# A change to a kernel

A Trainium2 kernel in raw Bass. Each change is traced through the code before it is run; then its result is given, and at the end why.

## The inputs

From the reference program:

~~~python
kernel_name = 'mk_decoder_preln_d1_seqx_r4_e43b97'
~~~

The reference program's inputs, by name, type and shape:

~~~text
x: float32 [16, 112, 512]
ctx_2048: float32 [16, 375, 512]
mask_BxS2_ik0: int32 [16, 375]
L0_attn_Wq: float32 [512, 512]
L0_attn_Wk: float32 [512, 512]
L0_attn_Wv: float32 [512, 512]
L0_attn_Wo: float32 [512, 512]
L0_attn_Wdown: float32 [32, 32]
L0_attn_Wup: float32 [32, 32]
L0_xattn_Wq: float32 [512, 512]
L0_xattn_bq: float32 [512]
L0_xattn_Wk: float32 [512, 512]
L0_xattn_bk: float32 [512]
L0_xattn_Wv: float32 [512, 512]
L0_xattn_bv: float32 [512]
L0_xattn_Wo: float32 [512, 512]
L0_xattn_bo: float32 [512]
L0_xattn_ln_gamma: float32 [512]
L0_xattn_ln_beta: float32 [512]
L0_xattn_residual_scale: float32 []
L0_ffn_W1: float32 [2048, 512]
L0_ffn_W2: float32 [512, 2048]
L0_ffn_W3: float32 [2048, 512]
~~~

## The kernel

This version passes the check below. Parts that the changes do not touch are left out, as marked.

~~~python
from contextlib import ExitStack
import concourse.bass as bass
from concourse import mybir
F32 = mybir.dt.float32
F32R = mybir.dt.float32r
I32 = mybir.dt.int32
ALU = mybir.AluOpType
ACT = mybir.ActivationFunctionType
AX_X = mybir.AxisListType.X
B, T, D = 16, 112, 512
S = 375
H, DH = 16, 32
F = 2048
P = 128
KC = D // P
HQ = P // DH
PAIRS = B // 2
PT = 2 * T
QT = HQ * T
KT = 3
KP = S // KT
SE = S + 1
EPS = 1e-5
SCALE = float(DH) ** -0.5
CLIP = 50.0
# ... lines 26 to 28 left out
HC = 256
# ... lines 30 to 32 left out
FGROUPS = [(0, 512), (512, 512), (1024, 512), (1536, 256)]
# ... lines 34 to 41 left out
def f32(ap):
    return ap.bitcast(F32)
class Memory:
    def __init__(self, nc, scope):
        self.nc, self.scope = nc, scope
    def sb(self, name, shape, dt=F32):
        return self.scope.enter_context(self.nc.sbuf_tensor(name, shape, dt))
    def ps(self, name, shape, dt=F32):
# ... lines 50 to 129 stand in the diff
        m = Memory(nc, scope)
        x = m.sb("x", [T, B * D])
# ... lines 132 to 137 left out
        xt = [m.sb(f"xt_{n}", [P, KC, PT], F32R) for n in ("hi", "lo")]
        k = [m.sb(f"k_{n}", [P, KC, PT], F32R) for n in ("hi", "lo")]
        kbd = [m.sb(f"kbd_{n}", [P, KC, 2, HQ, T], F32R) for n in ("hi", "lo")]
        q = [m.sb(f"q_{n}", [P, KC, PT], F32R) for n in ("hi", "lo")]
        v = m.sb("v", [T, 2, D])
        mx = m.sb("mx", [T, 2, 8])
        bias = m.sb("bias", [T, 2, 8])
        e = m.sb("e", [T, 2, 8, T])
        total = m.sb("total", [T, 2, 8])
        rtotal = m.sb("rtotal", [T, 2, 8])
# ... lines 148 to 162 stand in the diff
            return x[:, bass.ds((2 * i + j) * D, D)]
        block = scope.enter_context(nc.Block())
        @block.sync
        def _(sp):
            def load(i, j):
                at = bass.ds(held(sp, (2 * i + j) * D), D)
                if not isinstance(i, int):
                    sp.wait_ge(x_in[j], 16 * i)
                sp.dma_start(x[:, at], dram["x"][:, at]).then_inc(x_in[j], 16)
            def fly_load(i):
                at = bass.ds(held(sp, i * B), B)
                if not isinstance(i, int):
                    sp.wait_ge(s["fly_out"], 16 * i)
                sp.dma_start(fly[:, 0], dram["w2"][:, at, :]).then_inc(s["fly_in"], 16)
            def fly_store(i):
                at = bass.ds(held(sp, i * B), B)
                sp.wait_ge(s["fly_step"], 8 * i + 8)
                sp.dma_start(dram["w2_fly"][:, at, :], fly[:, 0]).then_inc(s["fly_out"], 16)
            def store(i, j):
                at, done = bass.ds(held(sp, (2 * i + j) * D), D), held(sp, 2 * i + j + 1)
                sp.wait_ge(s["x1_done"], done)
# ... lines 184 to 195 stand in the diff
            store(0, 1)
            with sp.Fori(2, PAIRS) as i:
                fly_store(i - 1)
# ... lines 199 to 205 stand in the diff
            for j in range(2):
                sp.wait_ge(x1_out[j], 16 * PAIRS)
        @block.gpsimd
        def _(pool):
            def layernorm(i):
                for j in range(2):
                    pool.wait_ge(s["aggr_done"], 2 * i + j + 1)
                    pool.tensor_tensor(veps[:, j], mv[:, j, 1:2], consts["eps"][0:T], ALU.add).then_inc(s["veps_done"], 1)
                    pool.wait_ge(s["veps_done"], 2 * i + j + 1)
                    pool.tensor_tensor(rstd[:, j], veps[:, j], consts["minus_half"][0:T], ALU.pow).then_inc(s["rstd_done"], 1)
# ... lines 216 to 219 left out
            def fly_stage(i, n):
                a, b = n % 2, (n + 1) % 2
                st = 1 << n
                src = fly[:, a].rearrange("p (g two s) c -> p two g s c", two=2, s=st)
                dst = fly[:, b].rearrange("p (g two s) c -> p two g s c", two=2, s=st)
                if n == 0:
                    pool.wait_ge(s["fly_in"], 16 * i + 16)
                else:
                    pool.wait_ge(s["fly_step"], 8 * i + 2 * n)
                pool.tensor_tensor(dst[:, 0], src[:, 0], src[:, 1], ALU.add).then_inc(s["fly_step"], 1)
                pool.tensor_tensor(dst[:, 1], src[:, 0], src[:, 1], ALU.subtract).then_inc(s["fly_step"], 1)
            def step(i, last):
                for u in range(UNITS):
                    normalise(i, u)
                    if u == 2 and not last:
# ... lines 235 to 241 stand in the diff
            step(PAIRS - 2, True)
            step(PAIRS - 1, True)
        @block.tensor
        def _(pe):
            def transpose_x(i, j):
                pe.wait_ge(s["xn_done"], 2 * i + j + 1)
# ... lines 248 to 258 left out
            def project(i, name, weights, half):
                if name == "q":
                    pe.wait_ge(s["k_lo_done"], 2 * i + half + 1)
                elif half == 0:
                    pe.wait_ge(s["xt_lo_done"], 2 * i + 2)
                for o in range(2):
                    mt = 2 * half + o
                    for c in range(KC):
                        last = three_pass(pe, gen[1 - half][:, o * PT:(o + 1) * PT],
                                          weights[0][:, c, mt * P:(mt + 1) * P], weights[1][:, c, mt * P:(mt + 1) * P],
                                          xt[0][:, c], xt[1][:, c], c == 0, c == KC - 1)
                last.then_inc(s[name + "_ready"], 1)
# ... lines 271 to 311 left out
            def output(i, j):
                pe.wait_ge(s["ot_lo_done"], 4 * i + 2 * j + 2)
                if j == 1 or known(i, PAIRS - 1):
                    pe.wait_ge(s["x1_done"], 2 * i + j)
# ... lines 316 to 320 left out
                last.then_inc(s["y_ready"], 1)
# ... lines 322 to 327 stand in the diff
                project_v(i, 0)
                if not first:
                    attend(i - 1, 3)
                scores(i, 1)
                if not first:
# ... lines 333 to 345 left out
                if more:
                    project(i + 1, "k", w["k"], 1)
                scores(i, 3)
                if more:
                    project(i + 1, "q", w["q"], 0)
                transpose_p(i, 2)
# ... lines 352 to 364 stand in the diff
            transpose_p(PAIRS - 1, 3)
            attend(PAIRS - 1, 3)
            output(PAIRS - 1, 1)
        @block.scalar
        def _(act):
# ... lines 370 to 394 left out
            def x_hi(i, j):
                act.wait_ge(s["xt_ready"], 2 * i + j + 1)
                if not known(i, 0):
                    act.wait_ge(s["v_ready"], 2 * i + j - 1)
                act.activation(xt[0][:, :, j * T:(j + 1) * T], gen[1 - j][:, 0:QT].rearrange("p (c t) -> p c t", c=KC),
                               ACT.Copy).then_inc(s["xt_hi_done"], 1)
            def hi(i, name, dst, half):
                act.wait_ge(s[name + "_ready"], 2 * i + half + 1)
                if not known(i, 0):
# ... lines 404 to 421 stand in the diff
                ot_hi(i, 0)
# ... lines 423 to 431 left out
                if more:
                    hi(i + 1, "q", q, 0)
                exp(i, 3, 1)
                pt_copy(i, 2)
                if more:
# ... lines 437 to 445 stand in the diff
            step(PAIRS - 1, False)
# ... lines 447 to 449 left out
        @block.vector
        def _(dve):
# ... lines 452 to 467 left out
            def x_lo(i, j):
                dve.wait_ge(s["xt_hi_done"], 2 * i + j + 1)
                dve.tensor_tensor(xt[1][:, :, j * T:(j + 1) * T], gen[1 - j][:, 0:QT].rearrange("p (c t) -> p c t", c=KC),
                                  f32(xt[0][:, :, j * T:(j + 1) * T]), ALU.subtract).then_inc(s["xt_lo_done"], 1)
# ... lines 472 to 484 left out
            def maximum(i, u):
                b = u % 2
                src = sc[0:T, 2 * b:2 * b + 2, 0:QT].rearrange("t n (h k) -> t n h k", h=HQ)
# ... lines 488 to 503 left out
            def ot_lo(i, u):
                j, b = u // 2, u % 2
                dve.wait_ge(s["ot_hi_done"], 4 * i + u + 1)
                dve.tensor_tensor(ot[1][:, j, 2 * b:2 * b + 2], av[:, b, 0:2 * T].rearrange("p (n t) -> p n t", n=2),
                                  f32(ot[0][:, j, 2 * b:2 * b + 2]), ALU.subtract).then_inc(s["ot_lo_done"], 1)
# ... lines 509 to 514 stand in the diff
                if not first:
                    ot_lo(i - 1, 2)
                place_k(i, 1, 0)
                if not first:
# ... lines 519 to 523 left out
                v_copy(i, 0)
# ... lines 525 to 530 stand in the diff
                    add_x(i - 1, 1)
                invert_total(i, 1)
                v_copy(i, 1)
                if more:
                    x_lo(i + 1, 0)
# ... lines 536 to 541 stand in the diff
                if more:
                    lo(i + 1, "k", k, 0)
                ot_lo(i, 1)
                if more:
                    lo(i + 1, "k", k, 1)
                maximum(i, 3)
                if more:
                    place_k(i + 1, 0, 0)
                    place_k(i + 1, 0, 1)
                    lo(i + 1, "q", q, 0)
                invert_total(i, 3)
                if more:
                    lo(i + 1, "q", q, 1)
# ... lines 555 to 569 stand in the diff
            step(0, True, True)
            with dve.Fori(1, PAIRS - 2) as i:
# ... lines 572 to 574 left out
            ot_lo(PAIRS - 1, 2)
# ... lines 576 to 639 stand in the diff
        xr = m.sb("xr", [T, 2, D])
# ... lines 641 to 644 left out
        rstd = m.sb("rstd2", [T, 2, 1])
# ... lines 646 to 653 stand in the diff
        esum = m.sb("esum", [KP, 2, QT])
        rz = m.sb("rz", [P, T])
        rzx = m.sb("rzx", [P, QT])
        on = m.sb("on", [P, QT])
        ot = [m.sb(f"ot2_{n}", [P, KC, T], F32R) for n in ("hi", "lo")]
        y = m.sb("y", [T, D])
# ... lines 660 to 675 stand in the diff
            return isinstance(i, int) and i in values
        block = scope.enter_context(nc.Block())
        @block.sync
        def _(sp):
            def context(n):
# ... lines 681 to 687 stand in the diff
                    sp.wait_ge(s["xn_done"], 2 * i)
                sp.dma_start(xa[:].rearrange("t j d -> t (j d)"), dram["x1"][:, at]).then_inc(s["xa_in"], 16)
            def residual(i, j):
                at = bass.ds(held(sp, (2 * i + j) * D), D)
                if not known(i, 0):
                    sp.wait_ge(x2_out[j], 16 * i)
                sp.dma_start(xr[:, j], dram["x1"][:, at]).then_inc(xr_in[j], 16)
            def store(i, j):
                at = bass.ds(held(sp, (2 * i + j) * T), T)
                sp.wait_ge(s["x2_step"], 3 * (2 * i + j) + 3)
                sp.dma_start(dram["x2"][at, :], xr[:, j]).then_inc(x2_out[j], 16)
            def step(i, first, more, more_pairs):
                if not first:
                    store(i - 1, 1)
                    residual(i, 1)
                if more:
                    context(2 * i + 3)
                if more_pairs:
                    pair(i + 2)
                store(i, 0)
                if more:
                    residual(i + 1, 0)
# ... lines 710 to 716 stand in the diff
            residual(0, 1)
            context(2)
            step(0, True, True, True)
            with sp.Fori(1, PAIRS - 2) as i:
# ... lines 721 to 727 left out
        def _(pool):
# ... lines 729 to 731 left out
                    pool.tensor_tensor(veps[:, j], mv[:, j, 1:2], c["eps"][0:T], ALU.add).then_inc(s["veps_done"], 1)
                    pool.wait_ge(s["veps_done"], 2 * i + j + 1)
                    pool.tensor_tensor(rstd[:, j], veps[:, j], c["minus_half"][0:T], ALU.pow).then_inc(s["rstd_done"], 1)
# ... lines 735 to 751 left out
                pool.tensor_tensor(y[:], y[:], c["gamma"][0:T], ALU.mult).then_inc(s["x2_step"], 1)
                pool.wait_ge(s["x2_step"], 3 * n + 1)
                pool.tensor_tensor(y[:], y[:], c["beta"][0:T], ALU.add).then_inc(s["x2_step"], 1)
                pool.wait_ge(s["x2_step"], 3 * n + 2)
                pool.wait_ge(xr_in[j], 16 * i + 16)
                pool.tensor_tensor(xr[:, j], xr[:, j], y[:], ALU.add).then_inc(s["x2_step"], 1)
            def step(i, j, last_pair):
                n = 2 * i + j
                sum_tiles(n, 0)
                sum_tiles(n, 1)
                if not known(n, 0):
                    tail_scale(n - 1)
                if j == 0 and not last_pair:
                    layernorm(i + 1)
                sum_tiles(n, 2)
# ... lines 767 to 773 stand in the diff
                step(i, 0, False)
# ... lines 775 to 780 left out
        def _(pe):
# ... lines 782 to 793 left out
            def transpose_x(i, j):
                pe.wait_ge(s["xn_done"], 2 * i + j + 1)
                for kc in range(KC):
                    last = pe.transpose(gen[j][:, kc * T:(kc + 1) * T], xn[:, j, kc * P:(kc + 1) * P], c["ident"][0:T, 0:T])
                last.then_inc(s["xt_ready"], 1)
# ... lines 799 to 849 left out
            def step(i, j, more, more_pairs):
# ... lines 851 to 894 left out
                if more:
                    pe.wait_ge(s["q_lo_done"], 2 * i + 4) if extra else pe.wait_ge(s["k_lo_done"], 4 * n + 8)
# ... lines 897 to 899 left out
                if more:
# ... lines 901 to 917 stand in the diff
# ... lines 918 to 925 left out
        def _(act):
# ... lines 927 to 938 left out
            def x_hi(i):
                for j in range(2):
                    act.wait_ge(s["xt_ready"], 2 * i + j + 1)
                    act.activation(xt[0][:, :, j * T:(j + 1) * T], gen[j][:, 0:QT].rearrange("p (c t) -> p c t", c=KC),
                                   ACT.Copy).then_inc(s["xt_hi_done"], 1)
# ... lines 944 to 968 left out
            def step(i, j, more, more_pairs, more_context):
# ... lines 970 to 993 left out
                if more:
                    place_q(n + 1, 1 - j, i + j)
                    for kt in range(KT):
                        v_copy(n + 1, 1 - j, kt, kt % 2)
# ... lines 998 to 1008 stand in the diff
# ... lines 1009 to 1011 left out
            with act.Fori(1, PAIRS - 1) as i:
# ... lines 1013 to 1019 left out
        def _(dve):
            def context_lo(n):
                for part, r in enumerate((slice(0, 2), slice(2, KC))):
                    dve.wait_ge(s["c_hi_done"], 2 * n + part + 1)
                    dve.tensor_tensor(ctx[1][:, r, 0:S], craw[:, r], f32(ctx[0][:, r, 0:S]), ALU.subtract).then_inc(s["c_lo_done"], 1)
# ... lines 1025 to 1041 left out
            def x_lo(i):
                for j in range(2):
                    dve.wait_ge(s["xt_hi_done"], 2 * i + j + 1)
                    dve.tensor_tensor(xt[1][:, :, j * T:(j + 1) * T], gen[j][:, 0:QT].rearrange("p (c t) -> p c t", c=KC),
                                      f32(xt[0][:, :, j * T:(j + 1) * T]), ALU.subtract).then_inc(s["xt_lo_done"], 1)
            def k_lo(n, slot, mt, g):
                dve.wait_ge(s["k_hi_done"], 4 * n + mt + 1)
                dve.scalar_tensor_tensor(out=k[slot][1][:, mt], in0=gen[g][:, 0:SE], scalar=c["bk"][:, mt:mt + 1],
                                         in1=f32(k[slot][0][:, mt]), op0=ALU.add, op1=ALU.subtract).then_inc(s["k_lo_done"], 1)
# ... lines 1051 to 1054 left out
                    last = dve.scalar_tensor_tensor(out=q[1][:, mt], in0=gen[g][:, o * PT:(o + 1) * PT], scalar=c["bq"][:, mt:mt + 1],
                                                    in1=f32(q[0][:, mt]), op0=ALU.add, op1=ALU.subtract)
# ... lines 1057 to 1072 left out
                    dve.tensor_scalar(e[:, u % 2, kt], sc[0:KP, r % 4, 0:QT], c["bound"][:, bass.ds(n * KT + kt, 1)],
                                      -CLIP / SCALE, ALU.min, ALU.max).then_inc(s["clip_done"], 1)
# ... lines 1075 to 1078 left out
                dve.tensor_tensor(y[:], gen[1][0:T, :], c["bo_full"][0:T], ALU.add).then_inc(s["y_done"], 1)
# ... lines 1080 to 1086 left out
                dve.tensor_scalar(y[:], y[:], ymv[:, 0:1], ysc[:, 3:4], ALU.subtract, ALU.mult).then_inc(s["d_done"], 1)
# ... lines 1088 to 1100 left out
            def step(i, j, more, more_pairs, more_context):
# ... lines 1102 to 1135 left out
# ... lines 1136 to 1149 stand in the diff
            step(0, 1, True, True, True)
            with dve.Fori(1, PAIRS - 1) as i:
# ... lines 1152 to 1164 left out
        xt = [m.sb(f"xt3_{n}", [P, KC, TOK], F32R) for n in ("hi", "lo")]
# ... lines 1166 to 1171 left out
        raw = [m.sb(f"raw_w{n}", [P, KC, HC]) for n in (1, 3)]
        raw2 = m.sb("raw_w2", [P, HT, D])
        wg = [[[m.sb(f"w{n}_{part}{slot}", [P, KC, HC], F32R) for part in ("hi", "lo")] for n in (1, 3)] for slot in range(2)]
        fly = [m.sb(f"fly_{n}", [P, HT, D], F32R) for n in ("hi", "lo")]
        w2 = [[m.sb(f"w2_{part}{slot}", [P, HT, D], F32R) for part in ("hi", "lo")] for slot in range(2)]
# ... lines 1177 to 1180 left out
        hid = [m.sb(f"hid_{n}", [P, 2, HT, 512], F32R) for n in ("hi", "lo")]
# ... lines 1182 to 1189 left out
        x_in, w_in = (s["x_in0"], s["x_in1"]), (s["w_in0"], s["w_in1"], s["w_in2"])
# ... lines 1191 to 1195 left out
        def known(i, *values):
            return isinstance(i, int) and i in values
        block = scope.enter_context(nc.Block())
# ... lines 1199 to 1235 left out
                    pool.tensor_tensor(veps[:, j], mv[:, j, 1:2], consts["eps"][:], ALU.add).then_inc(s["veps_done"], 1)
                    pool.wait_ge(s["veps_done"], 2 * i + j + 1)
                    pool.tensor_tensor(rstd[:, j], veps[:, j], consts["minus_half"][:], ALU.pow).then_inc(s["rstd_done"], 1)
# ... lines 1239 to 1254 left out
            def transpose_x(i):
                for j in range(2):
                    pe.wait_ge(s["xn_done"], 2 * i + j + 1)
                    if i:
                        pe.wait_ge(s["xt_lo_done"], 2 * i + j - 1)
                    if i == TP - 1:
                        pe.wait_ge(s["y_done"], 3 + j)
                    for kc in range(KC):
                        last = pe.transpose(psy[:, j, kc * P:(kc + 1) * P], xn[:, j, kc * P:(kc + 1) * P], consts["ident"][:])
                    last.then_inc(s["xt_ready"], 1)
# ... lines 1265 to 1299 left out
                        pe.wait_ge(s["xt_lo_done"], 2 * (TP - 2 + tile // 4) + tile % 2 + 1)
# ... lines 1301 to 1330 left out
            def x_hi(i):
                for j in range(2):
                    act.wait_ge(s["xt_ready"], 2 * i + j + 1)
                    act.activation(xt[0][:, :, bass.ds((2 * i + j) * P, P)], psy[:, j].rearrange("p (c t) -> p c t", c=KC),
                                   ACT.Copy).then_inc(s["xt_hi_done"], 1)
            def split_hi(c, slot, parts):
                for n in parts:
                    dst, src = ((wg[slot][0][0], raw[0]), (wg[slot][1][0], raw[1]), (fly[0], raw2))[n]
                    act.wait_ge(w_in[n], 16 * c + 16 if n < 2 else 32 * c + 32)
                    if n == 2 and not known(c, 0):
                        act.wait_ge(s["fly_ready"], HT * c)
                    act.activation(dst[:], src[:], ACT.Copy).then_inc(s["w_hi_done"], 1)
# ... lines 1343 to 1383 left out
                    dve.bn_stats(st[:, j], xtile(2 * i + j)).then_inc(s["stats_done"], 1)
# ... lines 1385 to 1397 left out
            def x_lo(i):
                for j in range(2):
                    dve.wait_ge(s["xt_hi_done"], 2 * i + j + 1)
                    at = bass.ds((2 * i + j) * P, P)
                    dve.tensor_tensor(xt[1][:, :, at], psy[:, j].rearrange("p (c t) -> p c t", c=KC), f32(xt[0][:, :, at]),
                                      ALU.subtract).then_inc(s["xt_lo_done"], 1)
            def split_lo(c, slot, parts):
                for n in parts:
                    dst, src = ((wg[slot][0], raw[0]), (wg[slot][1], raw[1]), (fly, raw2))[n]
                    dve.wait_ge(s["w_hi_done"], 3 * c + n + 1)
                    dve.tensor_tensor(dst[1][:], src[:], f32(dst[0][:]), ALU.subtract).then_inc(s["w_lo_done"], 1)
# ... lines 1409 to 1422 left out
                    dve.wait_ge(s["y_ready"], FT * c + tile + 1)
# ... lines 1424 to 1466 left out
def build(nc, dram):
    with ExitStack() as root:
        sems = Memory(nc, root)
        consts = {"ident": sems.sb("ident", [P, P]), "eps": sems.sb("eps", [P, 1]), "minus_half": sems.sb("minus_half", [P, 1])}
# ... lines 1471 to 1489 stand in the diff
    def stationary(w):
# ... lines 1491 to 1501 left out
    sel = np.zeros((P, KC, DH), np.float32)
    spread = np.zeros((P, KC, P), np.float32)
# ... lines 1504 to 1527 left out
    dram = {n[3:]: nc.dram_tensor(n, a.shape, mybir.dt.from_np(a.dtype), kind="ExternalInput").ap() for n, a in arrays.items()}
# ... lines 1529 to 1535 left out
~~~

## The check

Each version is built for the chip and then run in the instruction-level simulator with its race detector on. The run must end, and the outputs must be finite and agree with the reference within bounds. A version can fail by a data race, a semaphore race, a deadlock, NaN or inf, wrong values, a read of memory that it has not written, or a refusal by the build. The simulator fills memory that was never written with NaN and refuses most reads of bytes that still belong to an earlier tile. The race detector takes semaphore waits and drains, with what follows from them, as order. Queue order serves between TensorE's matmuls and transposes, except in the row-tile case below; on another engine it does not order a compute instruction's write after an earlier compute instruction's read, whatever the distance. It also counts as data races, when nothing orders them, two engines on one PSUM bank and 32-partition quadrant, reads included; two matmuls from different row tiles of one tiling mode into one bank and quadrant; and two Pool instructions in which different Q7 cores both read or both write the same 16 partitions, the cores being counted from each operand's start partition. A wait on an engine's compute instruction covers its earlier compute instructions. Most reads of SBUF or PSUM bytes last written under another tensor's name are refused, padding included.

## Change 1, to the kernel above

~~~diff
--- before.py
+++ after.py
@@ -50,80 +50,7 @@
         return self.scope.enter_context(self.nc.psum_tensor(name, shape, dt))
     def sem(self, name):
         return self.scope.enter_context(self.nc.semaphore(name))
-def build_prep(nc, dram, w, consts, sems):
-    with ExitStack() as scope:
-        m = Memory(nc, scope)
-        wq_nat = m.sb("wq_nat", [P, KC, D])
-        wv_nat = m.sb("wv_nat", [P, KC, D])
-        wk_raw = m.sb("wk_raw", [P, KC * D])
-        wo_raw = m.sb("wo_raw", [P, KC * D])
-        down_bd = m.sb("down_bd", [P, P])
-        up_bd = m.sb("up_bd", [P, P])
-        fold_q = m.sb("fold_q", [P, P])
-        fold_v = m.sb("fold_v", [P, P])
-        ps = m.ps("ps_prep", [P, 8, 512])
-        zeroed, diag_in, wq_in, wv_in, wk_in, wo_in, const_in = (
-            sems.sem(n) for n in ("zeroed", "diag_in", "wq_in", "wv_in", "wk_in", "wo_in", "const_in"))
-        folds_done, folds_copied, q_folded, v_folded, hi_done, prep_done = (
-            sems.sem(n) for n in ("folds_done", "folds_copied", "q_folded", "v_folded", "prep_hi_done", "prep_done"))
-        block = scope.enter_context(nc.Block())
-        @block.sync
-        def _(sp):
-            sp.dma_start(wk_raw[:], dram["wk"].rearrange("p c n -> p (c n)")).then_inc(wk_in, 16)
-            sp.dma_start(wq_nat[:], dram["wq"]).then_inc(wq_in, 16)
-            sp.wait_ge(zeroed, 2)
-            for g in range(HQ):
-                r = slice(DH * g, DH * g + DH)
-                sp.dma_start(down_bd[r, r], dram["wdown_t"]).then_inc(diag_in, 16)
-                sp.dma_start(up_bd[r, r], dram["wup"]).then_inc(diag_in, 16)
-            sp.dma_start(wv_nat[:], dram["wv"]).then_inc(wv_in, 16)
-            sp.dma_start(wo_raw[:], dram["wo"].rearrange("p c n -> p (c n)")).then_inc(wo_in, 16)
-            sp.dma_start(consts["ident"][:], dram["ident"]).then_inc(const_in, 16)
-            sp.wait_ge(const_in, 16)
-        @block.gpsimd
-        def _(pool):
-            pool.memset(down_bd[:], 0.0).then_inc(zeroed, 1)
-            pool.memset(up_bd[:], 0.0).then_inc(zeroed, 1)
-            pool.memset(consts["eps"][:], EPS).then_inc(zeroed, 1)
-            pool.memset(consts["minus_half"][:], -0.5).then_inc(zeroed, 1)
-        @block.tensor
-        def _(pe):
-            pe.wait_ge(diag_in, 16 * 2 * HQ)
-            pe.matmul(ps[:, 0, 0:P], down_bd[:], down_bd[:], start=True, stop=True)
-            pe.matmul(ps[:, 1, 0:P], down_bd[:], up_bd[:], start=True, stop=True).then_inc(folds_done, 1)
-            pe.wait_ge(folds_copied, 2)
-            for nat, fold, base, arrived, done in ((wq_nat, fold_q, 0, wq_in, q_folded),
-                                                   (wv_nat, fold_v, 4, wv_in, v_folded)):
-                pe.wait_ge(arrived, 16)
-                for c in range(KC):
-                    for o in range(KC):
-                        last = pe.matmul(ps[:, base + c, o * P:(o + 1) * P], nat[:, o, c * P:(c + 1) * P],
-                                         fold[:], start=True, stop=True)
-                    last.then_inc(done, 1)
-        @block.scalar
-        def _(act):
-            for n, (raw, arrived, dst) in enumerate(((wk_raw, wk_in, w["k"]), (wo_raw, wo_in, w["o"]))):
-                act.wait_ge(arrived, 16)
-                act.activation(dst[0][:].rearrange("p c n -> p (c n)"), raw[:], ACT.Copy).then_inc(hi_done, 1)
-            for n, (base, done, dst) in enumerate(((0, q_folded, w["q"]), (4, v_folded, w["v"]))):
-                for c in range(KC):
-                    act.wait_ge(done, c + 1)
-                    act.activation(dst[0][:, c, :], ps[:, base + c, :], ACT.Copy).then_inc(hi_done, 1)
-        @block.vector
-        def _(dve):
-            dve.wait_ge(folds_done, 1)
-            dve.tensor_copy(fold_q[:], ps[:, 0, 0:P]).then_inc(folds_copied, 1)
-            dve.tensor_copy(fold_v[:], ps[:, 1, 0:P]).then_inc(folds_copied, 1)
-            for n, (raw, dst) in enumerate(((wk_raw, w["k"]), (wo_raw, w["o"]))):
-                dve.wait_ge(hi_done, n + 1)
-                dve.tensor_tensor(dst[1][:].rearrange("p c n -> p (c n)"), raw[:],
-                                  f32(dst[0][:].rearrange("p c n -> p (c n)")), ALU.subtract).then_inc(prep_done, 1)
-            for n, (base, dst) in enumerate(((0, w["q"]), (4, w["v"]))):
-                for c in range(KC):
-                    dve.wait_ge(hi_done, 2 + n * KC + c + 1)
-                    dve.tensor_tensor(dst[1][:, c, :], ps[:, base + c, :], f32(dst[0][:, c, :]),
-                                      ALU.subtract).then_inc(prep_done, 1)
-def build_self(nc, dram, w, consts, sems):
+def build_self(nc, dram, w, raw, consts, c, sems):
     UNITS = 4
     FLY_STAGES = ((), (0,), (1,), (2, 3))
     with ExitStack() as scope:
@@ -148,15 +75,21 @@
         pt = m.sb("pt", [T, 2, 8, T])
         ot = [m.sb(f"ot_{n}", [P, 2, KC, T], F32R) for n in ("hi", "lo")]
         fly = m.sb("fly", [P, 2, B, BCOL])
+        down_bd = m.sb("down_bd", [P, P])
+        up_bd = m.sb("up_bd", [P, P])
+        fold_q = m.sb("fold_q", [P, P])
+        fold_v = m.sb("fold_v", [P, P])
         gen = [m.ps(f"gen{n}", [P, 512]) for n in range(2)]
         sc = m.ps("sc", [P, 4, 512])
         av = m.ps("av", [P, 2, 512])
         names = ("x_in0 x_in1 stats_done aggr_done veps_done rstd_done xn_done xt_ready xt_hi_done xt_lo_done "
                  "k_ready k_hi_done k_lo_done kbd_done q_ready q_hi_done q_lo_done v_ready v_done "
                  "sc_done mx_done bias_done exp_done rtotal_done norm_done pt_ready pt_done av_done "
-                 "ot_hi_done ot_lo_done y_ready x1_done x1_out0 x1_out1 fly_in fly_step fly_out kbd_zeroed").split()
+                 "ot_hi_done ot_lo_done y_ready x1_done x1_out0 x1_out1 fly_in fly_step fly_out kbd_zeroed "
+                 "zeroed diag_in const_in raw_in0 raw_in1 folds_done folds_copied q_folded v_folded w_hi_done w_lo_done").split()
         s = {n: sems.sem("s_" + n) for n in names}
-        x_in, x1_out = (s["x_in0"], s["x_in1"]), (s["x1_out0"], s["x1_out1"])
+        x_in, x1_out, raw_in = ((s[n + "0"], s[n + "1"]) for n in ("x_in", "x1_out", "raw_in"))
+        K_SPLIT, Q_SPLIT, V_SPLIT, O_SPLIT, XK_SPLIT, XQ_SPLIT, XV_SPLIT = 1, 1 + KC, 1 + 2 * KC, 2 + 2 * KC, 3 + 2 * KC, 4 + 2 * KC, 5 + 2 * KC
         def known(i, *values):
             return isinstance(i, int) and i in values
         def xb(i, j):
@@ -184,12 +117,30 @@
                 if not isinstance(i, int):
                     sp.wait_ge(x1_out[j], 16 * i)
                 sp.dma_start(dram["x1"][:, at], x[:, at]).then_inc(x1_out[j], 16)
+            sp.dma_start(consts["ident"][:], dram["ident"]).then_inc(s["const_in"], 16)
             load(0, 0)
             load(0, 1)
+            sp.dma_start(raw[0][:], dram["wk"]).then_inc(raw_in[0], 16)
+            sp.wait_ge(s["zeroed"], 2)
+            for g in range(HQ):
+                r = slice(DH * g, DH * g + DH)
+                sp.dma_start(down_bd[r, r], dram["wdown_t"]).then_inc(s["diag_in"], 16)
+                sp.dma_start(up_bd[r, r], dram["wup"]).then_inc(s["diag_in"], 16)
+            sp.dma_start(raw[1][:], dram["wq"]).then_inc(raw_in[1], 16)
+            sp.wait_ge(s["w_lo_done"], K_SPLIT)
+            sp.dma_start(raw[0][:], dram["wv"]).then_inc(raw_in[0], 16)
+            load(1, 0)
+            load(1, 1)
+            sp.wait_ge(s["q_folded"], KC)
+            sp.dma_start(raw[1][:], dram["wo"]).then_inc(raw_in[1], 16)
             fly_load(0)
-            with sp.Fori(1, PAIRS) as i:
+            with sp.Fori(2, PAIRS) as i:
                 for j in range(2):
                     load(i, j)
+            sp.wait_ge(s["v_folded"], KC)
+            sp.dma_start(raw[0][:], dram["xk"]).then_inc(raw_in[0], 16)
+            sp.wait_ge(s["w_lo_done"], O_SPLIT)
+            sp.dma_start(raw[1][:], dram["xq"]).then_inc(raw_in[1], 16)
             fly_store(0)
             fly_load(1)
             store(0, 0)
@@ -199,7 +150,13 @@
                 fly_load(i)
                 for j in range(2):
                     store(i - 1, j)
+            sp.wait_ge(s["w_lo_done"], XK_SPLIT)
+            sp.dma_start(raw[0][:], dram["xv"]).then_inc(raw_in[0], 16)
+            sp.wait_ge(s["w_lo_done"], XQ_SPLIT)
+            sp.dma_start(raw[1][:], dram["xo"]).then_inc(c["xo_in"], 16)
             fly_store(PAIRS - 1)
+            sp.wait_ge(s["w_lo_done"], XV_SPLIT)
+            sp.dma_start(raw[0][:, :, 0:S], dram["ctx"][:, 0:KC * S].rearrange("p (c s) -> p c s", c=KC)).then_inc(c["c_in"], 16)
             for j in range(2):
                 store(PAIRS - 1, j)
             sp.wait_ge(s["fly_out"], 16 * PAIRS)
@@ -235,7 +192,14 @@
                         layernorm(i + 2)
                     for n in FLY_STAGES[u]:
                         fly_stage(i, n)
+            pool.memset(down_bd[:], 0.0).then_inc(s["zeroed"], 1)
+            pool.memset(up_bd[:], 0.0).then_inc(s["zeroed"], 1)
+            pool.memset(consts["eps"][:], EPS).then_inc(s["zeroed"], 1)
+            pool.memset(consts["minus_half"][:], -0.5).then_inc(s["zeroed"], 1)
+            pool.wait_ge(s["zeroed"], 4)
             layernorm(0)
+            for n in range(2):
+                pool.memset(f32(kbd[n][:]), 0.0).then_inc(s["kbd_zeroed"], 1)
             layernorm(1)
             with pool.Fori(0, PAIRS - 2) as i:
                 step(i, False)
@@ -322,6 +286,8 @@
             def step(i, more):
                 first = known(i, 0)
                 scores(i, 0)
+                if known(i, 1):
+                    pe.wait_ge(s["w_lo_done"], O_SPLIT)
                 if not first:
                     output(i - 1, 0)
                     transpose_p(i - 1, 3)
@@ -352,13 +318,31 @@
                 if more:
                     project(i + 1, "q", w["q"], 1)
                 attend(i, 2)
+            def fold(nat, mat, arrived, done):
+                pe.wait_ge(*arrived)
+                for c in range(KC):
+                    for o in range(KC):
+                        last = pe.matmul(sc[:, c, o * P:(o + 1) * P], nat[:, o, c * P:(c + 1) * P], mat[:], start=True, stop=True)
+                    last.then_inc(done, 1)
+            pe.wait_ge(s["const_in"], 16)
             for j in range(2):
                 transpose_x(0, j)
-            for name in "kq":
-                for half in range(2):
-                    project(0, name, w[name], half)
+            pe.wait_ge(s["diag_in"], 16 * 2 * HQ)
+            pe.matmul(av[:, 0, 0:P], down_bd[:], down_bd[:], start=True, stop=True)
+            pe.matmul(av[:, 1, 0:P], down_bd[:], up_bd[:], start=True, stop=True).then_inc(s["folds_done"], 1)
+            pe.wait_ge(s["folds_copied"], 2)
+            fold(raw[1], fold_q, (raw_in[1], 16), s["q_folded"])
+            pe.wait_ge(s["w_lo_done"], K_SPLIT)
+            for half in range(2):
+                project(0, "k", w["k"], half)
+            pe.wait_ge(s["w_lo_done"], Q_SPLIT)
+            fold(raw[0], fold_v, (raw_in[0], 32), s["v_folded"])
+            for half in range(2):
+                project(0, "q", w["q"], half)
+            pe.wait_ge(s["w_lo_done"], V_SPLIT)
             step(0, True)
-            with pe.Fori(1, PAIRS - 1) as i:
+            step(1, True)
+            with pe.Fori(2, PAIRS - 1) as i:
                 step(i, True)
             step(PAIRS - 1, False)
             output(PAIRS - 1, 0)
@@ -404,18 +388,33 @@
                     act.wait_ge(s["kbd_done"], 4 * i) if name == "k" else act.wait_ge(s["sc_done"], 4 * i)
                 act.activation(dst[0][:, 2 * half:2 * half + 2], gen[1 - half][:, 0:2 * PT].rearrange("p (o t) -> p o t", o=2),
                                ACT.Copy).then_inc(s[name + "_hi_done"], 1)
+            def split_hi(name, b, loads):
+                act.wait_ge(raw_in[b], 16 * loads)
+                act.activation(w[name][0][:], raw[b][:], ACT.Copy).then_inc(s["w_hi_done"], 1)
+            def folded_hi(name, done):
+                for c in range(KC):
+                    act.wait_ge(done, c + 1)
+                    act.activation(w[name][0][:, c], sc[:, c], ACT.Copy).then_inc(s["w_hi_done"], 1)
             def step(i, more):
                 first = known(i, 0)
                 if not first:
                     ot_hi(i - 1, 2)
                 exp(i, 0, 0)
                 exp(i, 0, 1)
+                if not more:
+                    split_hi("k", 0, 3)
+                    split_hi("q", 1, 3)
                 if not first:
                     pt_copy(i - 1, 3)
                     ot_hi(i - 1, 3)
                 exp(i, 1, 0)
                 exp(i, 1, 1)
                 pt_copy(i, 0)
+                if first:
+                    split_hi("o", 1, 2)
+                if not more:
+                    act.wait_ge(s["v_ready"], 2 * PAIRS)
+                    split_hi("v", 0, 4)
                 if more:
                     x_hi(i + 1, 0)
                     x_hi(i + 1, 1)
@@ -437,9 +436,13 @@
                     hi(i + 1, "q", q, 1)
             for j in range(2):
                 x_hi(0, j)
-            for name, dst in (("k", k), ("q", q)):
-                for half in range(2):
-                    hi(0, name, dst, half)
+            split_hi("k", 0, 1)
+            folded_hi("q", s["q_folded"])
+            for half in range(2):
+                hi(0, "k", k, half)
+            folded_hi("v", s["v_folded"])
+            for half in range(2):
+                hi(0, "q", q, half)
             step(0, True)
             with act.Fori(1, PAIRS - 1) as i:
                 step(i, True)
@@ -509,6 +512,13 @@
             def add_x(i, j):
                 dve.wait_ge(s["y_ready"], 2 * i + j + 1)
                 dve.tensor_tensor(xb(i, j), gen[1][0:T, :], xb(i, j), ALU.add).then_inc(s["x1_done"], 1)
+            def split_lo(name, b, count):
+                dve.wait_ge(s["w_hi_done"], count)
+                dve.tensor_tensor(w[name][1][:], raw[b][:], f32(w[name][0][:]), ALU.subtract).then_inc(s["w_lo_done"], 1)
+            def folded_lo(name, count):
+                for c in range(KC):
+                    dve.wait_ge(s["w_hi_done"], count - KC + c + 1)
+                    dve.tensor_tensor(w[name][1][:, c], sc[:, c], f32(w[name][0][:, c]), ALU.subtract).then_inc(s["w_lo_done"], 1)
             def step(i, more, more_stats):
                 first = known(i, 0)
                 maximum(i, 0)
@@ -525,6 +535,9 @@
                 if not first:
                     ot_lo(i - 1, 3)
                 maximum(i, 1)
+                if not more:
+                    split_lo("k", 0, XK_SPLIT)
+                    split_lo("q", 1, XQ_SPLIT)
                 if more:
                     layernorm_apply(i + 1, 1)
                 if not first:
@@ -536,6 +549,10 @@
                     x_lo(i + 1, 1)
                 ot_lo(i, 0)
                 maximum(i, 2)
+                if first:
+                    split_lo("o", 1, O_SPLIT)
+                if not more:
+                    split_lo("v", 0, XV_SPLIT)
                 if more_stats:
                     layernorm_stats(i + 2)
                 invert_total(i, 2)
@@ -555,15 +572,19 @@
             layernorm_stats(0)
             for j in range(2):
                 layernorm_apply(0, j)
-            for n in range(2):
-                dve.memset(f32(kbd[n][:]), 0.0).then_inc(s["kbd_zeroed"], 1)
             for j in range(2):
                 x_lo(0, j)
+            dve.wait_ge(s["folds_done"], 1)
+            dve.tensor_copy(fold_q[:], av[:, 0, 0:P]).then_inc(s["folds_copied"], 1)
+            dve.tensor_copy(fold_v[:], av[:, 1, 0:P]).then_inc(s["folds_copied"], 1)
+            split_lo("k", 0, K_SPLIT)
+            folded_lo("q", Q_SPLIT)
             for half in range(2):
                 lo(0, "k", k, half)
             dve.wait_ge(s["kbd_zeroed"], 2)
             place_k(0, 0, 0)
             place_k(0, 0, 1)
+            folded_lo("v", V_SPLIT)
             for half in range(2):
                 lo(0, "q", q, half)
             layernorm_stats(1)
@@ -576,64 +597,7 @@
             add_x(PAIRS - 1, 0)
             ot_lo(PAIRS - 1, 3)
             add_x(PAIRS - 1, 1)
-def build_prep_cross(nc, dram, w, c, sems):
-    with ExitStack() as scope:
-        m = Memory(nc, scope)
-        raw = {n: m.sb(f"raw_{n}", [P, KC, D]) for n in "qkvo"}
-        bv = m.sb("bv", [P, KC])
-        bv_wide = m.sb("bv_wide", [P, KC, P])
-        bo = m.sb("bo", [P, D])
-        mask = m.sb("mask", [KP, B * KT], I32)
-        maskf = m.sb("maskf", [KP, B * KT])
-        ps = m.ps("ps_prep2", [P, 512])
-        s = {n: sems.sem("pc_" + n) for n in
-             "q_in k_in v_in o_in small_in hi_done lo_done wide_done bias_ready setup mask_step rs_step".split()}
-        block = scope.enter_context(nc.Block())
-        @block.sync
-        def _(sp):
-            for n in "kvqo":
-                sp.dma_start(raw[n][:], dram["x" + n]).then_inc(s[n + "_in"], 16)
-            for dst, src in ((bv[:], dram["bv"]), (c["bq"][:], dram["bq"]), (c["bk"][:], dram["bk"]),
-                             (bo[:], dram["bo"].to_broadcast([P, D])), (c["gamma"][:], dram["gamma"].to_broadcast([P, D])),
-                             (c["beta"][:], dram["beta"].to_broadcast([P, D])), (c["rs"][:], dram["rs"].to_broadcast([P, 1])),
-                             (mask[:], dram["mask"]), (c["sel"][:], dram["sel"]), (c["spread"][:], dram["spread"])):
-                sp.dma_start(dst, src).then_inc(s["small_in"], 16)
-        @block.scalar
-        def _(act):
-            for n in "kvqo":
-                act.wait_ge(s[n + "_in"], 16)
-                act.activation(w[n][0][:], raw[n][:], ACT.Copy).then_inc(s["hi_done"], 1)
-        @block.vector
-        def _(dve):
-            for i, n in enumerate("kvqo"):
-                dve.wait_ge(s["hi_done"], i + 1)
-                dve.tensor_tensor(w[n][1][:], raw[n][:], f32(w[n][0][:]), ALU.subtract).then_inc(s["lo_done"], 1)
-            dve.wait_ge(s["bias_ready"], 1)
-            dve.tensor_tensor(c["bo_full"][:], ps[:], bo[:], ALU.add).then_inc(s["setup"], 1)
-            dve.tensor_copy(maskf[:], mask[:]).then_inc(s["mask_step"], 1)
-            dve.wait_ge(s["mask_step"], 1)
-            dve.tensor_scalar(c["bound"][:], maskf[:], 0.5, 2 * CLIP / SCALE, ALU.is_gt, ALU.mult).then_inc(s["mask_step"], 1)
-            dve.wait_ge(s["mask_step"], 2)
-            dve.tensor_scalar(c["bound"][:], c["bound"][:], -CLIP / SCALE, None, ALU.add).then_inc(s["mask_step"], 1)
-            dve.tensor_scalar(c["rs"][:], c["rs"][:], 0.0, 0.3, ALU.max, ALU.min).then_inc(s["rs_step"], 1)
-            dve.wait_ge(s["rs_step"], 1)
-            dve.tensor_tensor(c["rs2"][:], c["rs"][:], c["rs"][:], ALU.mult).then_inc(s["rs_step"], 1)
-        @block.gpsimd
-        def _(pool):
-            pool.wait_ge(s["small_in"], 160)
-            pool.tensor_copy(bv_wide[:], bv[:].unsqueeze(2).to_broadcast([P, KC, P])).then_inc(s["wide_done"], 1)
-            pool.memset(f32(c["ctx"][0][:, :, S:SE]), 0.0).then_inc(s["setup"], 1)
-            pool.memset(f32(c["ctx"][1][:, :, S:SE]), 0.0).then_inc(s["setup"], 1)
-            for n in range(2):
-                pool.memset(f32(c["qbd"][n][:]), 0.0).then_inc(s["setup"], 1)
-        @block.tensor
-        def _(pe):
-            pe.wait_ge(s["wide_done"], 1)
-            pe.wait_ge(s["o_in"], 16)
-            for k in range(KC):
-                last = pe.matmul(ps[:], bv_wide[:, k], raw["o"][:, k], start=(k == 0), stop=(k == KC - 1))
-            last.then_inc(s["bias_ready"], 1)
-def build_cross(nc, dram, w, c, sems):
+def build_cross(nc, dram, w, raw, c, sems):
     with ExitStack() as scope:
         m = Memory(nc, scope)
         xa = m.sb("xa", [T, 2, D])
@@ -646,8 +610,9 @@
         xn = m.sb("xn2", [T, 2, D])
         xt = [m.sb(f"xt2_{n}", [P, KC, PT], F32R) for n in ("hi", "lo")]
         q = [m.sb(f"q2_{n}", [P, KC, PT], F32R) for n in ("hi", "lo")]
-        qbd, ctx = c["qbd"], c["ctx"]
-        craw = m.sb("craw", [P, KC, S])
+        qbd = [m.sb(f"qbd_{n}", [P, KC, HQ, T], F32R) for n in ("hi", "lo")]
+        ctx = [m.sb(f"ctx_{n}", [P, KC, SE], F32R) for n in ("hi", "lo")]
+        craw = raw[0][:, :, 0:S]
         k = [[m.sb(f"k2_{n}{j}", [P, KC, SE], F32R) for n in ("hi", "lo")] for j in range(2)]
         v = m.sb("v2", [KP, 2, KT, D])
         e = m.sb("e2", [KP, 2, KT, QT])
@@ -660,16 +625,25 @@
         yst = m.sb("yst", [T, 6])
         ymv = m.sb("ymv", [T, 2])
         ysc = m.sb("ysc", [T, 4])
+        bv = m.sb("bv", [P, KC])
+        bv_wide = m.sb("bv_wide", [P, KC, P])
+        bo = m.sb("bo", [P, D])
+        mask = m.sb("mask", [KP, B * KT], I32)
+        maskf = m.sb("maskf", [KP, B * KT])
+        for name, shape in (("bq", [P, KC]), ("bk", [P, KC]), ("bo_full", [P, D]), ("gamma", [P, D]), ("beta", [P, D]),
+                            ("rs", [P, 1]), ("rs2", [P, 1]), ("bound", [KP, B * KT]), ("sel", [P, KC, DH]), ("spread", [P, KC, P])):
+            c[name] = m.sb(name, shape)
         gen = [m.ps(f"gen2_{n}", [P, 512]) for n in range(2)]
         sc = m.ps("sc2", [P, 4, 512])
         av = m.ps("av2", [P, 512])
         z = m.ps("z2", [P, 512])
-        names = ("xa_in xr_in0 xr_in1 c_in x2_out0 x2_out1 stats_done aggr_done veps_done rstd_done xn_done xt_ready "
+        names = ("xa_in xr_in0 xr_in1 x2_out0 x2_out1 stats_done aggr_done veps_done rstd_done xn_done xt_ready "
                  "xt_hi_done xt_lo_done q_ready q_hi_done q_lo_done qbd_hi_done qbd_lo_done c_hi_done c_lo_done "
                  "k_ready k_hi_done k_lo_done v_ready v_done sc_done clip_done exp_done esum_step av_done z_done "
                  "rz_done zx_ready rzx_done on_done ot_hi_done ot_lo_done y_ready y_done yst_done ymv_done ysc_step "
-                 "d_done x2_step").split()
+                 "d_done x2_step small_in wide_done bias_ready bias_added setup mask_step rs_step xo_hi_done xo_lo_done").split()
         s = {n: sems.sem("c_" + n) for n in names}
+        s["c_in"], s["xo_in"] = c["c_in"], c["xo_in"]
         xr_in, x2_out = (s["xr_in0"], s["xr_in1"]), (s["x2_out0"], s["x2_out1"])
         LASTB = B - 1
         def known(i, *values):
@@ -681,7 +655,7 @@
                 at = bass.ds(held(sp, n * KC * S), KC * S)
                 if not known(n, 0):
                     sp.wait_ge(s["c_lo_done"], 2 * n)
-                sp.dma_start(craw[:].rearrange("p c s -> p (c s)"), dram["ctx"][:, at]).then_inc(s["c_in"], 16)
+                sp.dma_start(craw, dram["ctx"][:, at].rearrange("p (c s) -> p c s", c=KC)).then_inc(s["c_in"], 16)
             def pair(i):
                 at = bass.ds(held(sp, i * 2 * D), 2 * D)
                 if not known(i, 0):
@@ -710,7 +684,12 @@
                 if more_pairs:
                     context(2 * i + 4)
             pair(0)
-            context(0)
+            for dst, src in ((bv[:], dram["bv"]), (c["bk"][:], dram["bk"]), (c["bq"][:], dram["bq"]),
+                             (bo[:], dram["bo"].to_broadcast([P, D])), (mask[:], dram["mask"]),
+                             (c["sel"][:], dram["sel"]), (c["spread"][:], dram["spread"]),
+                             (c["rs"][:], dram["rs"].to_broadcast([P, 1])), (c["gamma"][:], dram["gamma"].to_broadcast([P, D])),
+                             (c["beta"][:], dram["beta"].to_broadcast([P, D]))):
+                sp.dma_start(dst, src).then_inc(s["small_in"], 16)
             context(1)
             pair(1)
             residual(0, 0)
@@ -767,7 +746,13 @@
                 if not known(n, 0):
                     tail(i - 1, 1) if j == 0 else tail(i, 0)
                 sum_tiles(n, 3)
+            for n in range(2):
+                pool.memset(f32(ctx[n][:, :, S:SE]), 0.0).then_inc(s["setup"], 1)
+            pool.wait_ge(s["small_in"], 160)
+            pool.tensor_copy(bv_wide[:], bv[:].unsqueeze(2).to_broadcast([P, KC, P])).then_inc(s["wide_done"], 1)
             layernorm(0)
+            for n in range(2):
+                pool.memset(f32(qbd[n][:]), 0.0).then_inc(s["setup"], 1)
             step(0, 0, False)
             step(0, 1, False)
             with pool.Fori(1, PAIRS - 1) as i:
@@ -901,17 +886,29 @@
                     pe.wait_ge(s["v_done"], 3 * n + 4)
                     project_v(n + 1, 2, 0)
                 sums(n, 3)
-            transpose_x(0, 0)
-            transpose_x(0, 1)
+            def bias():
+                pe.wait_ge(s["wide_done"], 1)
+                pe.wait_ge(s["xo_in"], 16)
+                for kc in range(KC):
+                    last = pe.matmul(av[:], bv_wide[:, kc], raw[1][:, kc], start=(kc == 0), stop=(kc == KC - 1))
+                last.then_inc(s["bias_ready"], 1)
+            pe.wait_ge(s["setup"], 2)
             for mt in range(KC):
-                pe.wait_ge(s["xt_lo_done"], mt + 1) if mt < 2 else pe.wait_ge(s["k_lo_done"], mt - 1)
+                if mt >= 2:
+                    pe.wait_ge(s["k_lo_done"], mt - 1)
                 project_k(0, 0, mt, mt % 2)
+            for j in range(2):
+                pe.wait_ge(s["k_lo_done"], 3 + j)
+                transpose_x(0, j)
+            bias()
             for half in range(2):
-                pe.wait_ge(s["k_lo_done"], 3 + half)
                 project_q(0, half, half)
             for kt in range(KT):
                 pe.wait_ge(s["q_lo_done"], kt + 1) if kt < 2 else pe.wait_ge(s["v_done"], 1)
                 project_v(0, kt, kt % 2)
+            pe.wait_ge(s["small_in"], 160)
+            pe.wait_ge(s["bias_added"], 1)
+            pe.wait_ge(s["xo_lo_done"], 1)
             step(0, 0, True, True)
             step(0, 1, True, True)
             with pe.Fori(1, PAIRS - 1) as i:
@@ -998,11 +995,15 @@
                 if more_context:
                     context_hi(n + 2)
             context_hi(0)
-            x_hi(0)
+            act.wait_ge(s["small_in"], 160)
             for mt in range(KC):
                 k_hi(0, 0, mt, mt % 2)
+            x_hi(0)
+            act.wait_ge(s["xo_in"], 16)
+            act.activation(w["o"][0][:], raw[1][:], ACT.Copy).then_inc(s["xo_hi_done"], 1)
             for half in range(2):
                 q_hi(0, half, half)
+            act.wait_ge(s["setup"], 4)
             place_q(0, 0, 0)
             for kt in range(KT):
                 v_copy(0, 0, kt, kt % 2)
@@ -1136,14 +1137,29 @@
                 clip(n, 3)
                 if more:
                     place_q(n + 1, 1 - j, i + j)
+            context_lo(0)
             layernorm_stats(0)
-            context_lo(0)
+            dve.wait_ge(s["small_in"], 160)
             layernorm_apply(0)
-            x_lo(0)
+            dve.tensor_copy(maskf[:], mask[:]).then_inc(s["mask_step"], 1)
+            dve.wait_ge(s["mask_step"], 1)
+            dve.tensor_scalar(c["bound"][:], maskf[:], 0.5, 2 * CLIP / SCALE, ALU.is_gt, ALU.mult).then_inc(s["mask_step"], 1)
+            dve.wait_ge(s["mask_step"], 2)
+            dve.tensor_scalar(c["bound"][:], c["bound"][:], -CLIP / SCALE, None, ALU.add).then_inc(s["mask_step"], 1)
+            dve.tensor_scalar(c["rs"][:], c["rs"][:], 0.0, 0.3, ALU.max, ALU.min).then_inc(s["rs_step"], 1)
+            dve.wait_ge(s["rs_step"], 1)
+            dve.tensor_tensor(c["rs2"][:], c["rs"][:], c["rs"][:], ALU.mult).then_inc(s["rs_step"], 1)
             for mt in range(KC):
                 k_lo(0, 0, mt, mt % 2)
+            x_lo(0)
+            dve.wait_ge(s["bias_ready"], 1)
+            dve.tensor_tensor(c["bo_full"][:], av[:], bo[:], ALU.add).then_inc(s["bias_added"], 1)
+            dve.wait_ge(s["xo_hi_done"], 1)
+            dve.tensor_tensor(w["o"][1][:], raw[1][:], f32(w["o"][0][:]), ALU.subtract).then_inc(s["xo_lo_done"], 1)
             for half in range(2):
                 q_lo(0, half, half)
+            dve.wait_ge(s["setup"], 4)
+            dve.wait_ge(s["mask_step"], 3)
             place_q(0, 0, 0)
             context_lo(1)
             step(0, 0, True, True, True)
@@ -1471,19 +1487,10 @@
         with ExitStack() as scope:
             m = Memory(nc, scope)
             w = {n: [m.sb(f"w{n}_{part}", [P, KC, D], F32R) for part in ("hi", "lo")] for n in "qkvo"}
-            build_prep(nc, dram, w, consts, sems)
-            build_self(nc, dram, w, consts, sems)
-        with ExitStack() as scope:
-            m = Memory(nc, scope)
-            w = {n: [m.sb(f"xw{n}_{part}", [P, KC, D], F32R) for part in ("hi", "lo")] for n in "qkvo"}
-            c = dict(consts)
-            for name, shape in (("bq", [P, KC]), ("bk", [P, KC]), ("bo_full", [P, D]), ("gamma", [P, D]), ("beta", [P, D]),
-                                ("rs", [P, 1]), ("rs2", [P, 1]), ("bound", [KP, B * KT]), ("sel", [P, KC, DH]), ("spread", [P, KC, P])):
-                c[name] = m.sb(name, shape)
-            c["qbd"] = [m.sb(f"qbd_{n}", [P, KC, HQ, T], F32R) for n in ("hi", "lo")]
-            c["ctx"] = [m.sb(f"ctx_{n}", [P, KC, SE], F32R) for n in ("hi", "lo")]
-            build_prep_cross(nc, dram, w, c, sems)
-            build_cross(nc, dram, w, c, sems)
+            raw = [m.sb(f"raw{n}", [P, KC, D]) for n in range(2)]
+            c = dict(consts, c_in=sems.sem("c_in"), xo_in=sems.sem("xo_in"))
+            build_self(nc, dram, w, raw, consts, c, sems)
+            build_cross(nc, dram, w, raw, c, sems)
         build_ffn(nc, dram, consts, sems)
 def layouts(i):
     import numpy as np
~~~

### Trace

1. Hunks in diff order.
- `build_prep` goes. `build_self` takes `raw` and `c`, and gains `down_bd`, `up_bd`, `fold_q`, `fold_v` and semaphores `zeroed` to `w_lo_done`.
- Self SP: loads of `raw[0]`/`raw[1]`, unrolled `load(1,j)`, later `xk xq xv xo` and context 0.
- Self Pool: six memsets. Self PE: folds in `sc`/`av`, unrolled `step(1, True)`. Self ACT/DVE: hi/lo splits.
- `build_prep_cross` goes. Cross gains its constants, `craw` as a view of `raw[0]`, a new prologue and bias in `av`.
- `build`: one `w` and one `raw` for both stages.

2. Space, cross stage, bytes per partition. `w` 65536, `raw` 16384, `bo_full`/`gamma`/`beta` 6144, `bq`/`bk`/`rs`/`rs2`/`bound` 232, `sel` 512, `spread` 2048: 90856. `xa`/`xr`/`xn` 12288, `xt`/`q` 14336, `qbd` 14336, `ctx` 12032, `k` 24064, `v` 12288, `e` 10752, `esum` 3584: 194536. `rz`/`rzx`/`on` 4032, `ot` 3584, `y` 2048, `bv_wide`/`bo` 4096, `bv`/`mask`/`maskf` 400, y statistics 48: 208744. Root constants add 520 and hidden statistics about 80: about 209344. The Trainium skill's SBUF page leaves about 208 KiB = 212992. About 3.6 KB remain, with some for rounding. Self: `w`+`raw` 81920, `x` 32768, six tensors of 7168, `kbd` 28672, `v` 4096, folds 2048, `xn` about 4096, `fly` about 8192 if BCOL is 64: near 205 KB. Both fit; BCOL and a few small sizes are unprinted.

3. Can a mixture of two loads meet `x_in` ≥ 16? `load(1, 0)` has an int `i`, so its own wait is skipped. SP has first passed `sp.wait_ge(s["w_lo_done"], K_SPLIT)`. DVE runs `layernorm_stats(0)` and `layernorm_apply` before `split_lo("k", 0, K_SPLIT)`, so the first loads had landed and been consumed. The loop from 2 waits for 32, 48, and so on. Closed.

4. Counts. `w_hi_done` and `w_lo_done` both run k 1, q 2-5, v 6-9, o 10, xk 11, xq 12, xv 13. The constants give 1, 5, 9, 10, 11, 12, 13. `folded_lo("q", 5)` waits 2..5 and `folded_lo("v", 9)` waits 6..9. They agree.

5. `raw[0]`: wk 16; wv after w_lo 1, when ACT has consumed 16; xk after `v_folded` 4, when PE has waited 32; xv after w_lo 11, when ACT has waited 48; context on `c_in` after w_lo 13. `raw[1]`: wq 16; wo after `q_folded` 4; xq after w_lo 10; xo on `xo_in` after w_lo 12. Each reload follows the last reader, and each wait on `raw_in` has one outstanding DMA. `split_hi` counts 1, 2, 3, 3, 4 match.

6. PSUM in the self prologue. The 128x128 products land in `av[:,0]` and `av[:,1]`; DVE copies them after `folds_done`, and PE waits for `folds_copied` 2. `fold` fills `sc` bank c with four 128-column blocks, each `start=True` with no accumulation, then increments. ACT reads bank c, DVE after `w_hi_done`. Fold v waits for Q_SPLIT, and scores follow V_SPLIT. No two engines share a bank at once.

7. `gen`: `project(0,"k",0)` waits `xt_lo_done` 2, which frees both banks. `project(0,"q",half)` waits `k_lo_done` half+1. Fine.

8. Does the prologue cycle? PE: transposes, folds, K_SPLIT, k, Q_SPLIT, fold v, q, V_SPLIT. ACT: x_hi, split k, folded q, hi k, folded v, hi q. DVE: x_lo, fold copies, split k, folded q, lo k, place, folded v, lo q. Each item needs only earlier items elsewhere. SP waits for `zeroed`, K_SPLIT, `q_folded`, `v_folded`, then O_SPLIT, which lies in DVE's step 0. That step needs x loads, already issued. Pool's step 0 needs only `fly_load(0)`, also issued. No cycle.

9. Pool memsets: SP's `zeroed` ≥ 2 comes from the first two; `pool.wait_ge(s["zeroed"], 4)` precedes the use of eps. `kbd` zeros precede DVE's `place_k` by `kbd_zeroed` 2. All are SBUF, legal for Pool.

10. `w["o"]` is first read in `output(0, 0)`, in step 1, after the O_SPLIT wait. Unrolling step 1 makes `i - 1` the int 0, so any guard on the int 0 inside `transpose_p` and `attend` might act for unit 3. Those bodies are left out; unit 2 of pair 0 already used the int 0 while needing the same buffer reuse. The printed part of `output` tests only `PAIRS - 1`.

11. Last step, i = 7. ACT overwrites `w["k"]` and `w["q"]` after `exp(7,0,1)`, which follows scores(7,0), issued on PE after all k and q projections of step 6. The Trainium skill's TensorE page says matmuls complete in program order. For `w["v"]` there is `act.wait_ge(s["v_ready"], 2 * PAIRS)`. The normal step has `x_hi(i+1,1)` at that point, waiting for `v_ready` 2(i+1)+1-1 = 2i+2, the same value at i = 7.

12. Can xv be stuck? SP must first pass `store(6,1)`, needing `add_x(6,1)`. DVE reaches it after split k and q, whose loads were issued long before. ACT has by then done `pt_copy(6,3)` and `ot_hi(6,3)`. `split_hi("v")` then receives 64. DVE's wait for 13 has no return path. No cycle.

13. Cross entry: `c_in` and `xo_in` DMAs may be in flight across the block edge, but readers wait for them: `xo_in` is printed, and the wait of `context_hi` is left out yet `c_in` existed for it. `context(1)` waits `c_lo_done` 2.

14. Cross PE drops the `xt_lo_done` waits. `project_k(0)` now needs `c_lo_done` itself, and `project_q` needs `xt_lo_done` itself, also for its bank. Both bodies are left out. `transpose_x` holds its data wait inside with bank waits at callers, and the dropped waits had the form of bank waits. Nothing printed shows a missing one.

15. `transpose_x(0,j)` follows `k_lo_done` 3+j: bank 0 is free after mt 2, bank 1 after mt 3. `small_in` has ten DMAs, 160. `setup` 2 covers the ctx columns and 4 covers `qbd`; ACT and DVE both wait for 4.

16. Is `rs2` read by Pool with no wait for `rs_step` 2? `bias` follows PE's wait for `k_lo_done` 4, later than `rs2` on DVE, and DVE then waits for `bias_ready`; Pool's `tail_scale` waits for `ymv_done`, which a later DVE compute instruction increments. Ordered. `bo_full` reaches its reader through `bias_added`, PE and `y_ready`. `bound` has `mask_step` 3.

17. `av` of the bias: PE waits for `bias_added` before step 0. `w["o"]`: `xo_lo_done`. Semaphore numbers drop slightly. `craw` as an AP slices as before.

18. No fault found. The riskiest access is the overwrite of `w["v"]` while self attention still runs; the `v_ready` 16 wait closes it. The remaining risk is in left-out waits of `project_k` and `project_q` and in the SBUF margin. The forecast is a pass.

Verdict before the run: it passes the check (chance of passing: 80 in 100).

### Result

The version passed the check.

## Why change 1 passed

A near version failed with a semaphore race:

~~~text
SemaphoreRace: Activation (I-4642) waits for semaphore $198 c_setup >= 4, which can be met by Pool (I-2520) (incremented it to 3), Pool (I-2521) (incremented it to 4) and also by Pool (I-2520) (incremented it to 3), DVE (I-5002) (incremented it to 5): on hardware the wait may pass after either.
~~~

From that version to this one:

~~~diff
--- before.py
+++ after.py
@@ -642,5 +642,5 @@
                  "k_ready k_hi_done k_lo_done v_ready v_done sc_done clip_done exp_done esum_step av_done z_done "
                  "rz_done zx_ready rzx_done on_done ot_hi_done ot_lo_done y_ready y_done yst_done ymv_done ysc_step "
-                 "d_done x2_step small_in wide_done bias_ready setup mask_step rs_step xo_hi_done xo_lo_done").split()
+                 "d_done x2_step small_in wide_done bias_ready bias_added setup mask_step rs_step xo_hi_done xo_lo_done").split()
         s = {n: sems.sem("c_" + n) for n in names}
         s["c_in"], s["xo_in"] = c["c_in"], c["xo_in"]
@@ -908,5 +908,5 @@
                 project_v(0, kt, kt % 2)
             pe.wait_ge(s["small_in"], 160)
-            pe.wait_ge(s["setup"], 5)
+            pe.wait_ge(s["bias_added"], 1)
             pe.wait_ge(s["xo_lo_done"], 1)
             step(0, 0, True, True)
@@ -1154,5 +1154,5 @@
             x_lo(0)
             dve.wait_ge(s["bias_ready"], 1)
-            dve.tensor_tensor(c["bo_full"][:], av[:], bo[:], ALU.add).then_inc(s["setup"], 1)
+            dve.tensor_tensor(c["bo_full"][:], av[:], bo[:], ALU.add).then_inc(s["bias_added"], 1)
             dve.wait_ge(s["xo_hi_done"], 1)
             dve.tensor_tensor(w["o"][1][:], raw[1][:], f32(w["o"][0][:]), ALU.subtract).then_inc(s["xo_lo_done"], 1)
~~~

The easiest place to break was the cross prologue's `setup` count. ACT and DVE both run `wait_ge(s["setup"], 4)` before `place_q(0, 0, 0)`. The 4 must mean Pool's four memsets: two for the `ctx` columns, two for `qbd`.

In the near version DVE's `bo_full` add also incremented `setup`. That add waits for `bias_ready`. PE's `bias()` waits for `wide_done`, which Pool raises after only the first two memsets; nothing printed orders the `qbd` memsets before the add. Three Pool increments plus DVE's could make 4, the pair the message names (I-2520 with I-5002, instead of I-2520 with I-2521). The wait could then pass with the memset of `qbd[1]` unfinished, and that memset could wipe what DVE's `place_q` had stored. That consequence is not run.

The passing version increments `s["bias_added"]` instead, and PE waits for `bias_added` 1 before `step(0, 0, True, True)`. Every printed increment of `setup` is now Pool's, so 4 has one meaning. The rule, that a wait must not be able to be met by either of two different sets of increments, comes from the message. The old `build_prep_cross` also mixed DVE and Pool on `setup`, but no printed line of it waits for `setup`.

On a chip. No chip run of this version is shown, and a pass in the simulator leaves that open.

The trace in hindsight. The forecast was right, but the decisive point was only half made. Step 15 says "4 covers `qbd`" without asking who else increments `setup`; step 17 mentions `bias_added` only for `av`. Step 18 ranks the overwrite of `w["v"]` as riskiest, while the near version failed on the `setup` count.

Step 8 is false in "Pool's step 0 needs only `fly_load(0)`": Pool's step also runs `normalise(i, u)` and, at u = 2, `layernorm(2)`, which waits for `aggr_done` 5 and 6. No cycle follows, since SP issues `load(2, j)` before it waits for `v_folded`; the load itself waits only for `x_in[j]` 32, from `load(1, j)`.

Steps 2, 10, 13, 14 and 16 rested partly on left-out lines. The pass settles the space margin, which the build judges, and the simulator's view of the bodies of `project_k` and `project_q` and the int guards of `step(1, True)`.

To carry over. When setup work is merged into a stage and an intermediate count is waited for, list every engine that increments that semaphore and check that no later increment from another engine can stand in for a missing one.
